# A change to a kernel

A Trainium2 kernel in raw Bass. Each change is traced through the code before it is run; then its result is given, and at the end why.

## The inputs

From the reference program:

~~~python
kernel_name = 'mk_prb_d1_jaxref_r8_3bb996'
_drawn_inputs = setup_inputs
def setup_inputs(seed: int=0):
    np.random.seed(seed)
    _w = jnp.asarray
    def _L0_attn_setup():
        import jax, jax.numpy as jnp
        import numpy as np
        H = 8
        LN_EPS = 1e-05
        key = jax.random.key(seed)
        ks = jax.random.split(key, 4)
        B, S, D = (4, 256, 128)
        x = jax.random.normal(ks[0], (B, S, D), dtype=jnp.float32)
        sc = 1.0 / np.sqrt(D)
        Wq = jax.random.normal(ks[1], (D, D), dtype=jnp.float32) * sc
        Wk = jax.random.normal(ks[2], (D, D), dtype=jnp.float32) * sc
        Wv = jax.random.normal(ks[3], (D, D * H), dtype=jnp.float32) * sc
        return {'x': x, 'Wq': Wq, 'bq': jnp.zeros((D,), jnp.float32), 'Wk': Wk, 'bk': jnp.zeros((D,), jnp.float32), 'Wv': Wv, 'bv': jnp.zeros((D * H,), jnp.float32), 'gamma': jnp.ones((D,), jnp.float32), 'beta': jnp.zeros((D,), jnp.float32)}
    _L0_attn_in = _L0_attn_setup()
    def _L0_ffn_setup():
        import jax, jax.numpy as jnp
        import numpy as np
        key = jax.random.key(seed)
        k_x, k_W, k_b, k_ids, k_w = jax.random.split(key, 5)
        N_ADAPTERS, D_OUT, D_IN = (32, 128, 128)
        B, S = (2, 256)
        K = 8
        x = jax.random.normal(k_x, (B, S, D_IN), dtype=jnp.float32)
        W = jax.random.normal(k_W, (N_ADAPTERS, D_OUT, D_IN), dtype=jnp.float32)
        b = jax.random.normal(k_b, (N_ADAPTERS, D_OUT), dtype=jnp.float32)
        ids = jax.random.randint(k_ids, (K,), 0, N_ADAPTERS, dtype=jnp.int64)
        weights = jax.random.uniform(k_w, (K,), dtype=jnp.float32)
        return {'x': x, 'W': W, 'b': b, 'ids': ids, 'weights': weights}
    _L0_ffn_in = _L0_ffn_setup()
    _d = {'L0_attn_x': _L0_attn_in['x'], 'L0_attn_Wq': _L0_attn_in['Wq'], 'L0_attn_bq': _L0_attn_in['bq'], 'L0_attn_Wk': _L0_attn_in['Wk'], 'L0_attn_bk': _L0_attn_in['bk'], 'L0_attn_Wv': _L0_attn_in['Wv'], 'L0_attn_bv': _L0_attn_in['bv'], 'L0_attn_gamma': _L0_attn_in['gamma'], 'L0_attn_beta': _L0_attn_in['beta'], 'L0_ffn_W': _L0_ffn_in['W'], 'L0_ffn_b': _L0_ffn_in['b'], 'L0_ffn_ids': _L0_ffn_in['ids'], 'L0_ffn_weights': _L0_ffn_in['weights']}
    _x0 = _d['L0_attn_x']
    _d['L0_attn_x'] = jax.random.normal(jax.random.fold_in(jax.random.key(seed), 1), (16, 256, 128), dtype=_x0.dtype)
    del _x0
    return _d
def setup_inputs(seed=0):
    import zlib
    import numpy as np
    out = dict(_drawn_inputs(seed))
    spreads = {'L0_attn_bq': (0.0, 0.8),
     'L0_attn_bk': (0.0, 0.8),
     'L0_attn_bv': (0.0, 0.493),
     'L0_attn_gamma': (1.0, 0.6),
     'L0_attn_beta': (0.0, 0.546)}
    factors = {}
    for name, (base, spread) in spreads.items():
        noise = np.random.default_rng([zlib.crc32(name.encode()), seed]).standard_normal(out[name].shape)
        drawn = base * np.exp(spread * noise) if base else spread * noise
        out[name] = jnp.asarray(drawn.astype(out[name].dtype))
    for name, factor in factors.items():
        out[name] = (out[name] * factor).astype(out[name].dtype)
    return out
~~~

## The kernel

This version passes the check below. Parts that the changes do not touch are left out, as marked.

~~~python
from contextlib import ExitStack
import concourse.bass as bass
from concourse import mybir
F32 = mybir.dt.float32
BF16 = mybir.dt.bfloat16
I32 = mybir.dt.int32
ALU = mybir.AluOpType
ACT = mybir.ActivationFunctionType
AX = mybir.AxisListType
P = 128
EPS = 1e-5
LEAD_PROJ, LEAD_VALUES = 4, 1
FIRST_SCORES, LEAD_SCORES = 10, 14
STACKS, TOKENS, VALUES, PARTS = 5, 7, 6, 4
EARLY_Z, MIDDLE_Z, EARLY_SPLIT, EARLY_QK = 2, 4, 1, 4
def build(nc, x, Wq, bq, Wk, bk, Wv, bv, gamma, beta, W, b, ids, weights, out):
    B, S, D = x.shape
    HG = Wv.shape[1]
    H = HG // D
    DK = D // H
    G = D // H
    K = ids.shape[0]
    N_AD = W.shape[0]
    TT = S // P
    NT = B * TT
    C = D // G
    A = S // C
    STACK = 6 * DK
    ROWS = STACK + 2
    HALF = H // 2
    SCALE = float(DK) ** -0.5
    assert D == P and A == 32 and G * C == D and HALF * A == P
    PAIRS = [(0, 3), (1, 4), (2, 5), (1, 3), (2, 4), (2, 3)]
    COPIES = 2 * len(PAIRS)
    x_tiles = x.rearrange("b (t p) d -> p (b t) d", p=P)
    out_tiles = out.rearrange("b (t p) d -> p (b t) d", p=P)
    with ExitStack() as ctx:
        def sb(name, shape, dt=F32):
            return ctx.enter_context(nc.sbuf_tensor(name, shape, dt))
        def ps(name, shape, dt=F32):
            return ctx.enter_context(nc.psum_tensor(name, shape, dt))
        def sem(name):
            return ctx.enter_context(nc.semaphore(name))
# ... lines 44 to 104 left out
        ROOTS = 2 * 5 * TT
# ... lines 106 to 110 left out
        def qk_bank(n):
            return vy_ps if n < EARLY_QK and n % 2 else qk_ps
        x_loaded = [sem(f"x_loaded{i}") for i in range(5)]
        ids_loaded, which_loaded, qk_loaded, wv_loaded = sem("ids_loaded"), sem("which_loaded"), sem("qk_loaded"), sem("wv_loaded")
# ... lines 115 to 123 left out
        bias_in_psum, vbias_ready = sem("bias_in_psum"), sem("vbias_ready")
        mixed_in_psum, mixed_in_sbuf = sem("mixed_in_psum"), sem("mixed_in_sbuf")
        value_weights_ready, out_bias_ready = sem("value_weights_ready"), sem("out_bias_ready")
        centered_ready = sem("centered_ready")
        z_early, z_middle, z_late = sem("z_early"), sem("z_middle"), sem("z_late")
        zt_in_psum, zt_in_sbuf = sem("zt_in_psum"), sem("zt_in_sbuf")
        qk_in_psum, qk_in_sbuf = sem("qk_in_psum"), sem("qk_in_sbuf")
        split_early, split_late = sem("split_early"), sem("split_late")
        stack_loaded = [sem(f"stack_loaded{i}") for i in range(STACKS)]
        rows_loaded = [sem(f"rows_loaded{i}") for i in range(STACKS)]
        max_scores, max_done = sem("max_scores"), sem("max_done")
        nmax_in_psum, high_ready, low_ready = sem("nmax_in_psum"), sem("high_ready"), sem("low_ready")
        exp_scores, exp_done, out_in_psum = sem("exp_scores"), sem("exp_done"), sem("out_in_psum")
        vy_in_psum, values_ready, adapters_ready = sem("vy_in_psum"), sem("values_ready"), sem("adapters_ready")
        att_ready, rden_ready, normed_ready = sem("att_ready"), sem("rden_ready"), sem("normed_ready")
        summed_ready, result_ready = sem("summed_ready"), sem("result_ready")
        stored = [sem(f"stored{i}") for i in range(2)]
        def release(engine, semaphore, value):
            if value > 0:
                engine.wait_ge(semaphore, value)
        def z_done(engine, n):
            if n < EARLY_Z:
                engine.wait_ge(z_early, TT * (n + 1))
            elif n < MIDDLE_Z:
                engine.wait_ge(z_middle, TT * (n + 1 - EARLY_Z))
            else:
                engine.wait_ge(z_late, TT * (n + 1 - MIDDLE_Z))
        def split_done(engine, n, step):
            if n < EARLY_SPLIT:
                engine.wait_ge(split_early, 4 * n + step + 1)
            else:
                engine.wait_ge(split_late, 3 * (n - EARLY_SPLIT) + step)
        def copied(engine, n):
            if n >= 0:
                engine.wait_ge(stack_loaded[n % STACKS], 16 * COPIES * (n // STACKS + 1))
        def copy_parts(engine, n, part):
            side = 0 if part < 3 else 1
            for group, pair in enumerate(PAIRS):
                if pair[side] == part:
                    engine.dma_start(stack[DK * group:DK * (group + 1), n % STACKS, side, :, :].rearrange("k h s -> k (h s)"),
                                     parts[:, n % PARTS, part, :]).then_inc(stack_loaded[n % STACKS], 16)
        def rows_done(engine, n):
            if n >= 0:
                engine.wait_ge(rows_loaded[n % STACKS], 32 * (n // STACKS + 1))
        STATS = [(0, TT), (TT, 2 * TT), (2 * TT, 5 * TT), (5 * TT, 10 * TT), (10 * TT, NT)]
        ROOT_GROUPS = 3
        def group_of(n):
            return max(g for g, (lo, hi) in enumerate(STATS) if lo <= n * TT)
        def scores_before(t):
            return min(B * H, t + 1 + LEAD_SCORES, FIRST_SCORES + 3 * (t + 1) // 2)
        def ahead(t):
            return range(scores_before(t - 1) if t else FIRST_SCORES, scores_before(t)) if t < B * H else range(0)
        def last_scored(t):
            return [n for n in range(1, B) if H * n + H - 1 in ahead(t)] if 0 <= t < B * H else []
        def load_adapters(engine, lo, hi):
            engine.wait_ge(which_loaded, 16)
            for k in range(lo, hi):
                which = engine.value_load(ids_sb[0:1, k:k + 1], min_val=0, max_val=N_AD - 1)
                engine.dma_start(wsel[:, k, :], W[bass.ds(which, 1)].rearrange("n o i -> o (n i)"))\
                      .then_inc(adapters_loaded, 16)
        block = ctx.enter_context(nc.Block())
        @block.sync
        def _(sp):
            def load_tokens(part):
                lo, hi = STATS[part]
                sp.dma_start(x_sb[:, lo:hi, :], x_tiles[:, lo:hi, :]).then_inc(x_loaded[part], 16)
            def copy(n, *which):
                if n < B:
                    release(sp, exp_scores, (n - STACKS + 1) * H)
                    for part in which:
                        if part in (2, 3):
                            sp.wait_ge(qk_in_sbuf, 2 * n + part - 1)
                        else:
                            split_done(sp, n, 2 if part in (1, 4) else 3)
                        copy_parts(sp, n, part)
            def write_rows(n):
                s = n % STACKS
                sp.wait_ge(high_ready, n + 1)
                sp.dma_start(stack[STACK:STACK + 1, s, 0, :, :].rearrange("r h s -> r (h s)"),
                             nmax_high[:, n % 2, :]).then_inc(rows_loaded[s], 16)
                sp.wait_ge(low_ready, n + 1)
                sp.dma_start(stack[STACK + 1:ROWS, s, 0, :, :].rearrange("r h s -> r (h s)"),
                             nmax_low[:, n % 2, :]).then_inc(rows_loaded[s], 16)
            def store(n):
                if 0 <= n:
                    sp.wait_ge(result_ready, n + 1)
                    sp.dma_start(out_tiles[:, n * TT:(n + 1) * TT, :], result[:, n % 2, :, :])\
                      .then_inc(stored[n % 2], 16)
            load_tokens(0)
            sp.dma_start(wq_sb[:, :], Wq).then_inc(qk_loaded, 16)
            sp.dma_start(wk_sb[:, :], Wk).then_inc(qk_loaded, 16)
            load_tokens(1)
            for side, bias in enumerate((bq, bk)):
                sp.dma_start(bqk_col[:, side:side + 1], bias.rearrange("(p a) -> p a", a=1)).then_inc(bias_loaded, 16)
            load_tokens(2)
            sp.dma_start(wv_sb[:, :], Wv).then_inc(wv_loaded, 16)
            load_adapters(sp, 0, 5)
            copy(0, 2, 1, 0)
            load_adapters(sp, 6, 7)
            load_tokens(3)
            sp.wait_ge(ones_set, 1)
            sp.dma_start(stack[STACK:ROWS, :, 1, :, :].rearrange("r s h n -> r s (h n)"), ones_bf[:, :])\
              .then_inc(ones_rows, 16)
            copy(1, 2, 3)
            copy(1, 1, 4, 0, 5)
            copy(2, 2, 3)
            load_tokens(4)
            write_rows(0)
            copy(2, 1, 4, 0, 5)
            for i in range(0, B + 1):
                copy(i + LEAD_PROJ - 1, 2, 3)
                store(i - 1)
                if i + 1 < B:
                    write_rows(i + 1)
                copy(i + LEAD_PROJ - 1, 1, 4, 0, 5)
            for q in stored:
                sp.wait_ge(q, 16 * B // 2)
        @block.gpsimd
        def _(pool):
            pool.memset(ident[:, :], 0.0).then_inc(pool_setup, 1)
            pool.memset(zeros[:, :], 0.0).then_inc(pool_setup, 1)
            pool.wait_ge(pool_setup, 2)
            pool.affine_select(out=ident[:, :], in_=ident[:, :], compare_op=ALU.not_equal, fill=1.0, base=0,
                               pattern=[[-1, P]], channel_multiplier=1).then_inc(ident_ready, 1)
            pool.wait_ge(ident_ready, 1)
            pool.tensor_copy(ident_bf[:, :], ident[:, :]).then_inc(ident_ready, 1)
            pool.tensor_copy(to_rows[:, :].rearrange("p (k h) -> p k h", k=DK),
                             ident[:, :].rearrange("p (h k) -> p k h", k=DK)).then_inc(order_ready, 1)
            pool.memset(ones_bf[:, :].bitcast(F32), 1.0 + 0.0019378662109375).then_inc(ones_set, 1)
            pool.memset(values[:, :, :, :, G:2 * G], 1.0).then_inc(pool_setup, 1)
            def diagonals():
                pool.wait_ge(mix_loaded, 32)
                pool.tensor_tensor(mix_ident[:, :, :], ident[:, :].rearrange("p (a d) -> p a d", a=1).to_broadcast([P, K, P]),
                                   mix_all[:, :].rearrange("p (k a) -> p k a", a=1).to_broadcast([P, K, P]), ALU.mult)\
                    .then_inc(diagonals_ready, 1)
            def sum_in_halves(summand, totals, semaphore):
                for done, total in enumerate(totals):
                    half = total.shape[2]
                    if done:
                        pool.wait_ge(semaphore, done)
                    pool.tensor_tensor(total, summand[:, :, 0:half], summand[:, :, half:2 * half], ALU.add)\
                        .then_inc(semaphore, 1)
                    summand = total
            def value_weights():
                pool.wait_ge(wv_loaded, 16)
                sum_in_halves(wv_sb[:, :].rearrange("p (n j) -> p n j", j=H),
                              (wv_four[:, :, :], wv_two[:, :, :], wv_sum[:, :].rearrange("p (n a) -> p n a", a=1)), wv_summed)
            def value_biases():
                pool.wait_ge(bv_loaded, 16)
                sum_in_halves(bv_sb[:, :].rearrange("p (n j) -> p n j", n=1),
                              tuple(v[:, :].rearrange("p (n j) -> p n j", n=1) for v in (bv_four, bv_two, bv_sum)), bv_summed)
                pool.wait_ge(bv_summed, 3)
                pool.tensor_scalar(bv_diag[:, :], ident[:, :], bv_sum[:, :], None, ALU.mult)
                pool.wait_ge(bias_loaded, 48)
                pool.tensor_scalar(beta_bc[:, :], ident_bf[:, :], 0.0, beta_col[:, :], ALU.mult, ALU.add)
                pool.tensor_scalar(mix_rows[:, :], ident_bf[0:K, :], 0.0, mix_col[:, :], ALU.mult, ALU.add)\
                    .then_inc(vbias_ready, 1)
            def normalize(n):
                if MIDDLE_Z <= n < B:
                    pool.wait_ge(rstd_ready, 1 + group_of(n))
                    release(pool, zt_in_psum, n - 3)
                    for t in range(TT):
                        tile = n * TT + t
                        pool.tensor_scalar(z[:, n % 4, t, :], x_sb[:, tile, :], mean_var[:, tile * 2:tile * 2 + 1],
                                           rstd[:, 1, tile:tile + 1], ALU.subtract, ALU.mult).then_inc(z_late, 1)
            def split(n):
                if EARLY_SPLIT <= n < B:
                    done = 3 * (n - EARLY_SPLIT)
                    qk_n, rest_n = qk32[:, n % PARTS, :, :], rest[:, n % 2, :, :]
                    low, middle, high = parts[:, n % PARTS, 0:6:5, :], parts[:, n % PARTS, 1:5:3, :], parts[:, n % PARTS, 2:4, :]
                    pool.wait_ge(qk_in_sbuf, 2 * n + 2)
                    pool.tensor_tensor(rest_n, qk_n, high, ALU.subtract).then_inc(split_late, 1)
                    pool.wait_ge(split_late, done + 1)
                    pool.tensor_copy(middle, rest_n).then_inc(split_late, 1)
                    pool.wait_ge(split_late, done + 2)
                    pool.tensor_tensor(low, rest_n, middle, ALU.subtract).then_inc(split_late, 1)
            def divide(n):
                if 0 <= n < B:
                    pool.wait_ge(rden_ready, n + 1)
                    pool.tensor_tensor(
                        normed[:, n % 2, :, :].rearrange("p t (c g) -> p (t c) g", g=G),
                        att[:, n % 2, :, :, 0:G].rearrange("p t c g -> p (t c) g"),
                        rden[:, n % 2, :, :].rearrange("p t (c a) -> p (t c) a", a=1).to_broadcast([P, TT * C, G]),
                        ALU.mult).then_inc(normed_ready, 1)
                    pool.wait_ge(normed_ready, n + 1)
                    pool.wait_ge(summed_ready, n + 1)
                    release(pool, stored[n % 2], 16 * (n // 2))
                    pool.tensor_tensor(result[:, n % 2, :, :].rearrange("p t d -> p (t d)"),
                                       normed[:, n % 2, :, :].rearrange("p t d -> p (t d)"),
                                       summed[:, n % 2, :, :].rearrange("p t d -> p (t d)"), ALU.add)\
                        .then_inc(result_ready, 1)
            def add_tokens(n):
                if 0 <= n < B:
                    pool.wait_ge(adapters_ready, TT * (n + 1))
                    release(pool, result_ready, n - 1)
                    pool.tensor_tensor(summed[:, n % 2, :, :].rearrange("p t d -> p (t d)"),
                                       adapters[:, n % VALUES, :, :].rearrange("p t d -> p (t d)"),
                                       x_flat[:, n * TT * D:(n + 1) * TT * D], ALU.add).then_inc(summed_ready, 1)
            def output_bias():
                pool.wait_ge(mixed_in_sbuf, 3)
                for t in range(TT):
                    last = pool.tensor_tensor(
                        out_bias[:, t, :].rearrange("p (c g) -> p c g", g=G),
                        adapter_bias[:, :].rearrange("p (c g) -> p c g", g=G),
                        value_bias[:, t:t + 1, :].to_broadcast([P, C, G]), ALU.add)
                last.then_inc(out_bias_ready, 1)
            steps = [0]
            def reciprocal_roots(group):
                lo, hi = STATS[group]
                v, y, h, t = var_in[:, :, lo:hi], rstd[:, :, lo:hi], minus_half[:, :, lo:hi], step[:, :, lo:hi]
                def link(ins):
                    steps[0] += 1
                    ins.then_inc(newton_done, 1)
                    pool.wait_ge(newton_done, steps[0])
                pool.wait_ge(seed_ready, group - ROOT_GROUPS + 1)
                pool.tensor_scalar(h, v, -0.5, None, ALU.mult)
                for last in (False, False, True):
                    link(pool.tensor_tensor(t, y, y, ALU.mult))
                    link(pool.tensor_tensor(t, t, h, ALU.mult))
                    link(pool.tensor_scalar(t, t, 1.5, None, ALU.add))
                    if last:
                        pool.tensor_tensor(y, y, t, ALU.mult).then_inc(rstd_ready, 1)
                        pool.wait_ge(rstd_ready, group + 1)
                    else:
                        link(pool.tensor_tensor(y, y, t, ALU.mult))
                link(pool.tensor_tensor(t[:, 1, :], v[:, 1, :], y[:, 1, :], ALU.mult))
                pool.tensor_tensor(ratio[:, lo:hi], t[:, 1, :], y[:, 0, :], ALU.mult).then_inc(ratio_ready, 1)
            pool.wait_ge(z_early, TT)
            diagonals()
            pool.wait_ge(ids_loaded, 16)
            pool.indirect_dma_start(bsel[:, :], None, b, bass.IndirectOffsetOnAxis(ap=ids_col[:, 0:1], axis=0))\
                .then_inc(abias_loaded, 16)
            pool.wait_ge(z_early, TT * EARLY_Z)
            value_weights()
            value_biases()
            split(1)
            normalize(4)
            split(2)
            output_bias()
            reciprocal_roots(ROOT_GROUPS)
            for i in range(0, B + 1):
                divide(i - 1)
                split(i + LEAD_PROJ - 1)
                add_tokens(i)
                if i == 4:
                    reciprocal_roots(ROOT_GROUPS + 1)
                normalize(i + LEAD_PROJ + 1)
        @block.scalar
        def _(act):
            act.dma_start(beta_col[:, :], beta.rearrange("(p a) -> p a", a=1)).then_inc(bias_loaded, 16)
            act.dma_start(gamma_col[:, :], gamma.rearrange("(p a) -> p a", a=1)).then_inc(qk_loaded, 16)
            act.dma_start(ids_sb[:, :], ids.rearrange("(a k) -> a k", a=1)).then_inc(which_loaded, 16)
            act.wait_ge(ones_ready, 1)
            nc.scalar.activation(warm[:, 0:1], ones[:, 0:1], ACT.Sqrt)
            act.dma_start(mix_all[:, :], weights.rearrange("(a k) -> a k", a=1).to_broadcast([P, K]))\
               .then_inc(mix_loaded, 16)
            act.dma_start(ids_col[:, :], ids.rearrange("(k a) -> k a", a=1)).then_inc(ids_loaded, 16)
            def roots(group):
                lo, hi = STATS[group]
                act.wait_ge(var_ready, 2 * group + 2)
                nc.scalar.activation(std0_ps[:, :, lo:hi], var_ps[:, :, lo:hi], ACT.Sqrt).then_inc(std_ready, 1)
            def weights_in_order():
                act.wait_ge(qk_loaded, 48)
                for w, scaled in ((wq_sb, wqg), (wk_sb, wkg)):
                    nc.scalar.activation(scaled[:, :].rearrange("p (k h) -> p k h", k=DK),
                                         w[:, :].rearrange("p (h k) -> p k h", k=DK), ACT.Copy, scale=gamma_col[:, :])\
                        .then_inc(weights_ready, 1)
            def negated_means(group):
                lo, hi = STATS[group]
                nc.scalar.activation(neg_mean[:, lo:hi], mean_var[:, :].rearrange("p (n a) -> p n a", a=2)[:, lo:hi, 0],
                                     ACT.Copy, scale=-1.0).then_inc(centered_ready, 1)
            def normalize(n):
                m = n - EARLY_Z
                act.wait_ge(rstd_ready, 1 + group_of(n))
                act.wait_ge(centered_ready, 1 + m)
                for t in range(TT):
                    tile = n * TT + t
                    last = nc.scalar.activation(centered[:, m % 2, t, :], x_sb[:, tile, :], ACT.Identity,
                                                bias=neg_mean[:, tile:tile + 1])
                last.then_inc(centered_ready, 1)
                act.wait_ge(centered_ready, 2 + m)
                for t in range(TT):
                    tile = n * TT + t
                    nc.scalar.activation(z[:, n % 4, t, :], centered[:, m % 2, t, :], ACT.Copy,
                                         scale=rstd[:, 1, tile:tile + 1]).then_inc(z_middle, 1)
            def mixed():
                act.wait_ge(mixed_in_psum, 2)
                nc.scalar.activation(w_vy[:, D:2 * D], adapt_ps, ACT.Copy).then_inc(mixed_in_sbuf, 1)
            def mixed_biases():
                nc.scalar.activation(adapter_bias[:, :], abias_ps, ACT.Copy).then_inc(mixed_in_sbuf, 1)
                for t in range(TT):
                    for j in range(HALF):
                        q, head = slice(A * j, A * j + A), (t * HALF + j) * G
                        last = nc.scalar.activation(value_bias[q, t, :], vbias_ps[q, head:head + G], ACT.Copy)
                last.then_inc(mixed_in_sbuf, 1)
            def exponential(n, u):
                if 0 <= n < B:
                    act.wait_ge(exp_scores, n * H + u + 1)
                    if u % HALF == 0:
                        release(act, out_in_psum, 2 * n + u // HALF - 1)
                    nc.scalar.activation(probs[:, u, :, :], exp_ps[u % 2][:, :, :], ACT.Exp, scale=SCALE)\
                        .then_inc(exp_done, 1)
            def tokens(n):
                if n < B:
                    act.wait_ge(zt_in_psum, n + 1)
                    release(act, vy_in_psum, n - TOKENS + 1)
                    nc.scalar.activation(zt_sb[:, n % TOKENS, :], zt_ps[:, 0:S], ACT.Copy).then_inc(zt_in_sbuf, 1)
            def queries_keys(n, side):
                if n < B:
                    if side == 0:
                        act.wait_ge(qk_in_psum, n + 1)
                        copied(act, n - PARTS)
                        if n == 0:
                            act.wait_ge(bias_ready, 1)
                    bias = bias_qk[:, side:side + 1]
                    made = qk_bank(n)[:, side, :]
                    if n >= EARLY_SPLIT:
                        nc.scalar.activation(qk32[:, n % PARTS, side, :], made, ACT.Identity, bias=bias)
                    nc.scalar.activation(parts[:, n % PARTS, 2 + side, :], made, ACT.Identity, bias=bias)\
                        .then_inc(qk_in_sbuf, 1)
            def maxima(n):
                if 0 <= n < B:
                    act.wait_ge(nmax_in_psum, n + 1)
                    rows_done(act, n - 2)
                    nc.scalar.activation(nmax_high[:, n % 2, :], nmax_ps, ACT.Copy).then_inc(high_ready, 1)
            def value_columns(n):
                if 0 <= n < B:
                    act.wait_ge(vy_in_psum, n + 1)
                    release(act, out_in_psum, 2 * (n - VALUES) + 2)
                    if n == 0:
                        act.wait_ge(pool_setup, 3)
                    for t in range(TT):
                        last = nc.scalar.activation(values[:, n % VALUES, t, :, 0:G],
                                                    vy_ps[:, t, 0:D].rearrange("p (h g) -> p h g", g=G), ACT.Copy)
                    last.then_inc(values_ready, 1)
            roots(0)
            weights_in_order()
            act.dma_start(mix_col[:, :], weights.rearrange("(k a) -> k a", a=1)).then_inc(mix_loaded, 16)
            load_adapters(act, 5, 6)
            tokens(0)
            act.dma_start(bv_sb[:, :], bv.rearrange("(n j) -> n j", j=H)).then_inc(bv_loaded, 16)
            roots(1)
            queries_keys(0, 0)
            queries_keys(0, 1)
            act.wait_ge(qk_in_sbuf, 2)
            copy_parts(act, 0, 3)
            tokens(1)
            split_done(act, 0, 2)
            copy_parts(act, 0, 4)
            split_done(act, 0, 3)
            copy_parts(act, 0, 5)
            queries_keys(1, 0)
            queries_keys(1, 1)
            load_adapters(act, 7, K)
            roots(2)
            negated_means(2)
            normalize(2)
            normalize(3)
            nc.scalar.activation(warm[:, 1:2], ones[:, 0:1], ACT.Exp)
            tokens(2)
            tokens(3)
            queries_keys(2, 0)
            queries_keys(2, 1)
            maxima(0)
            mixed()
            queries_keys(3, 0)
            queries_keys(3, 1)
            mixed_biases()
            for i in range(0, B + 1):
                for u in range(H):
                    exponential(i, u)
                    if u == 2:
                        tokens(i + LEAD_PROJ)
                    for n in last_scored(i * H + u - 1):
                        maxima(n)
                    if (i, u) == (0, 1):
                        value_columns(0)
                    if u == 3:
                        value_columns(i + LEAD_VALUES)
                    if u >= 6:
                        queries_keys(i + LEAD_PROJ, u - 6)
        @block.vector
        def _(dve):
            done = [0]
            def link(ins):
                done[0] += 1
                ins.then_inc(dve_setup, 1)
                dve.wait_ge(dve_setup, done[0])
            mv = mean_var[:, :].rearrange("p (n a) -> p n a", a=2)
            def tile_statistics(lo, hi):
                for n in range(lo, hi):
                    last = nc.vector.bn_stats(bn[:, n, :], x_sb[:, n, :])
                link(last)
                for n in range(lo, hi):
                    last = nc.vector.bn_aggr(mv[:, n, :], bn[:, n, :])
                link(last)
            def variances(group):
                lo, hi = STATS[group]
                made = var_ps if group < ROOT_GROUPS else var_in
                nc.vector.tensor_scalar(made[:, 0, lo:hi], mv[:, lo:hi, 1], EPS, None, ALU.add).then_inc(var_ready, 1)
                nc.vector.tensor_scalar(made[:, 1, lo:hi], mv[:, lo:hi, 1], 1.0 + EPS, EPS * EPS,
                                        ALU.mult, ALU.add).then_inc(var_ready, 1)
            def deviations(group):
                lo, hi = STATS[group]
                v, s0, s1 = (a[:, :, lo:hi] for a in (var_ps, std0_ps, std_ps))
                r0, h1 = rstd0[:, :, lo:hi], half_std[:, :, lo:hi]
                dve.wait_ge(std_ready, group + 1)
                link(nc.vector.reciprocal(r0, s0))
                link(nc.vector.scalar_tensor_tensor(h1, v, 0.5, r0, ALU.mult, ALU.mult))
                link(nc.vector.scalar_tensor_tensor(s1, s0, 0.5, h1, ALU.mult, ALU.add))
                nc.vector.reciprocal(rstd[:, :, lo:hi], s1).then_inc(rstd_ready, 1)
                dve.wait_ge(rstd_ready, group + 1)
            def seeds(group):
                lo, hi = STATS[group]
                dve.wait_ge(var_ready, 2 * group + 2)
                link(nc.vector.tensor_scalar(rstd[:, :, lo:hi].bitcast(I32), var_in[:, :, lo:hi].bitcast(I32), 1, None,
                                             ALU.logical_shift_right))
                nc.vector.tensor_scalar(rstd[:, :, lo:hi].bitcast(I32), rstd[:, :, lo:hi].bitcast(I32), -1, 0x5f3759df,
                                        ALU.mult, ALU.add).then_inc(seed_ready, 1)
            def ratios():
                hi = STATS[ROOT_GROUPS][0]
                link(nc.vector.tensor_tensor(ratio[:, 0:hi], std_ps[:, 1, 0:hi], rstd[:, 0, 0:hi], ALU.mult))
            def normalize(n):
                for t in range(TT):
                    tile = n * TT + t
                    nc.vector.tensor_scalar(z[:, n % 4, t, :], x_sb[:, tile, :], mean_var[:, tile * 2:tile * 2 + 1],
                                            rstd[:, 1, tile:tile + 1], ALU.subtract, ALU.mult).then_inc(z_early, 1)
            def split(n):
                low, middle, high = parts[:, n, 0:6:5, :], parts[:, n, 1:5:3, :], parts[:, n, 2:4, :]
                dve.wait_ge(qk_in_sbuf, 2 * n + 2)
                for side in range(2):
                    nc.vector.scalar_tensor_tensor(rest_ps[:, side, :], qk_bank(n)[:, side, :], bias_qk[:, side:side + 1],
                                                   parts[:, n, 2 + side, :], ALU.add, ALU.subtract).then_inc(split_early, 1)
                dve.wait_ge(split_early, 4 * n + 2)
                nc.vector.tensor_copy(middle, rest_ps[:, :, :]).then_inc(split_early, 1)
                dve.wait_ge(split_early, 4 * n + 3)
                nc.vector.tensor_tensor(low, rest_ps[:, :, :], middle, ALU.subtract).then_inc(split_early, 1)
            def bias_in_order_of_heads():
                dve.wait_ge(bias_heads_in_psum, 1)
                nc.vector.tensor_tensor(bias_heads[:, :], bias_heads_ps, bqk_col[:, :], ALU.add)\
                    .then_inc(bias_heads_ready, 1)
            def biases():
                dve.wait_ge(bias_in_psum, 1)
                nc.vector.tensor_copy(bias_qk[:, :], bias_ps).then_inc(bias_ready, 1)
            def value_weights():
                dve.wait_ge(wv_summed, 3)
                nc.vector.tensor_scalar(w_vy[:, 0:D], wv_sum[:, :], gamma_col[:, :], None, ALU.mult)\
                    .then_inc(value_weights_ready, 1)
            def maximum(m):
                n, u = m // H, m % H
                if u == 0:
                    release(dve, nmax_in_psum, n - 1)
                dve.wait_ge(max_scores, m + 1)
                nc.vector.tensor_reduce(nmax[:, n % 2, u * TT:(u + 1) * TT], max_ps[u % 2][:, :, :], AX.X,
                                        ALU.max, negate=True).then_inc(max_done, 1)
            def maxima_low(n):
                dve.wait_ge(high_ready, n + 1)
                rows_done(dve, n - 2)
                nc.vector.tensor_tensor(nmax_low[:, n % 2, :], nmax_ps, nmax_high[:, n % 2, :], ALU.subtract)\
                    .then_inc(low_ready, 1)
            def mixture(n):
                if 0 <= n < B:
                    if n == 0:
                        dve.wait_ge(out_bias_ready, 1)
                    group = group_of(n)
                    if group >= ROOT_GROUPS and STATS[group][0] == n * TT:
                        dve.wait_ge(ratio_ready, group - ROOT_GROUPS + 1)
                    dve.wait_ge(values_ready, n + 1)
                    release(dve, summed_ready, n - VALUES + 1)
                    for t in range(TT):
                        tile = n * TT + t
                        nc.vector.scalar_tensor_tensor(adapters[:, n % VALUES, t, :], vy_ps[:, t, D:2 * D],
                                                       ratio[:, tile:tile + 1], out_bias[:, t, :],
                                                       ALU.mult, ALU.add).then_inc(adapters_ready, 1)
            def attended(n):
                if 0 <= n < B:
                    dve.wait_ge(out_in_psum, 2 * n + 2)
                    release(dve, normed_ready, n - 1)
                    nc.vector.transpose(att[:, n % 2, :, :, :].rearrange("p t c g -> p (t c) g"),
                                        out_ps[:, :].rearrange("p (t a c) -> p t c a", t=TT, c=C))\
                        .then_inc(att_ready, 1)
            def denominators(n):
                if 0 <= n < B:
                    dve.wait_ge(att_ready, n + 1)
                    nc.vector.reciprocal(rden[:, n % 2, :, :], att[:, n % 2, :, :, G]).then_inc(rden_ready, 1)
            nc.vector.memset(ones[:, :], 1.0).then_inc(ones_ready, 1)
            dve.wait_ge(x_loaded[0], 16)
            tile_statistics(*STATS[0])
            variances(0)
            deviations(0)
            normalize(0)
            dve.wait_ge(bias_loaded, 48)
            bias_in_order_of_heads()
            dve.wait_ge(x_loaded[1], 16)
            tile_statistics(*STATS[1])
            variances(1)
            biases()
            deviations(1)
            normalize(1)
            split(0)
            dve.wait_ge(x_loaded[2], 16)
            tile_statistics(*STATS[2])
            variances(2)
            deviations(2)
            ratios()
            for m in range(H):
                maximum(m)
            value_weights()
            dve.wait_ge(x_loaded[3], 16)
            tile_statistics(STATS[3][0], STATS[3][0] + 4)
            maxima_low(0)
            tile_statistics(STATS[3][0] + 4, STATS[3][1])
            variances(3)
            seeds(3)
            for m in range(H, FIRST_SCORES):
                maximum(m)
            for i in range(0, B + 1):
                for u in range(H):
                    for m in ahead(i * H + u):
                        maximum(m)
                    for n in last_scored(i * H + u - 2):
                        maxima_low(n)
                    if u == 1:
                        attended(i - 1)
                        denominators(i - 1)
                    if (i, u) == (0, 2):
                        mixture(0)
                    if u == 5:
                        mixture(i + LEAD_VALUES)
                    if i in (1, 2, 3) and u == 6:
                        lo = STATS[4][0] + 4 * (i - 1)
                        if i == 1:
                            dve.wait_ge(x_loaded[4], 16)
                        tile_statistics(lo, lo + 4)
                        if i == 3:
                            variances(4)
                            seeds(4)
        @block.tensor
        def _(pe):
            issued = {"zt": 0, "nmax": 0}
            pe.wait_ge(ident_ready, 2)
            def keep_warm(count):
                for _ in range(count):
                    nc.tensor.matmul(max_ps[1][:, :, :].rearrange("p t s -> p (t s)"), ident_bf[:, :], zeros[:, :].bitcast(BF16), start=True, stop=True,
                                     skip_group_check=True)
            def bias_in_order_of_heads():
                pe.wait_ge(qk_loaded, 48)
                pe.wait_ge(bias_loaded, 48)
                nc.tensor.matmul(bias_heads_ps[:, 0:1], wq_sb[:, :], beta_col[:, :], start=True, stop=True)
                nc.tensor.matmul(bias_heads_ps[:, 1:2], wk_sb[:, :], beta_col[:, :], start=True, stop=True)\
                    .then_inc(bias_heads_in_psum, 1)
            def biases():
                pe.wait_ge(order_ready, 1)
                pe.wait_ge(bias_heads_ready, 1)
                nc.tensor.matmul(bias_ps, to_rows[:, :], bias_heads[:, :], start=True, stop=True).then_inc(bias_in_psum, 1)
            def mixed_biases():
                pe.wait_ge(abias_loaded, 16)
                pe.wait_ge(vbias_ready, 1)
                nc.tensor.matmul(abias_ps, mix_rows[:, :], bsel[:, :], start=True, stop=True)
                pe.wait_ge(wv_summed, 3)
                nc.tensor.matmul(vbias_ps, beta_bc[:, :], wv_sum[:, :], start=True, stop=False)
                nc.tensor.matmul(vbias_ps, ones[:, :], bv_diag[:, :], start=False, stop=True).then_inc(mixed_in_psum, 1)
            def mixing(lo, hi):
                if lo == 0:
                    pe.wait_ge(diagonals_ready, 1)
                    pe.wait_ge(adapters_loaded, 16 * K)
                for k in range(lo, hi):
                    last = nc.tensor.matmul(adapt_ps, wsel[:, k, :], mix_ident[:, k, :],
                                            start=(k == 0), stop=(k == K - 1))
                if hi == K:
                    last.then_inc(mixed_in_psum, 1)
            def score(m):
                n, u = m // H, m % H
                s = n % STACKS
                if u == 0:
                    copied(pe, n)
                release(pe, max_done, m - 1)
                for t in range(TT):
                    last = nc.tensor.matmul(max_ps[u % 2][:, t, :], stack[0:STACK, s, 0, u, t * P:(t + 1) * P],
                                            stack[0:STACK, s, 1, u, :], start=True, stop=True)
                last.then_inc(max_scores, 1)
            def shifted(n, u):
                if 0 <= n < B:
                    s = n % STACKS
                    if u == 0:
                        rows_done(pe, n)
                        if n == 0:
                            pe.wait_ge(ones_rows, 16)
                    release(pe, exp_done, n * H + u - 1)
                    for t in range(TT):
                        last = nc.tensor.matmul(exp_ps[u % 2][:, t, :], stack[:, s, 1, u, t * P:(t + 1) * P],
                                                stack[:, s, 0, u, :], start=True, stop=True)
                    last.then_inc(exp_scores, 1)
            def product(n, group):
                if 0 <= n < B:
                    pe.wait_ge(exp_done, n * H + (group + 1) * HALF)
                    if group == 0:
                        if n == 0:
                            pe.wait_ge(mixed_in_sbuf, 3)
                        pe.wait_ge(values_ready, n + 1)
                        release(pe, att_ready, n)
                    for t in range(TT):
                        for j in range(HALF):
                            u = group * HALF + j
                            last = nc.tensor.matmul(out_ps[j * A:(j + 1) * A, group * S:(group + 1) * S],
                                                    values[:, n % VALUES, t, u, :], probs[:, u, t, :],
                                                    start=(t == 0), stop=(t == TT - 1), skip_group_check=True)
                    last.then_inc(out_in_psum, 1)
            def transposes(n):
                if n < B:
                    z_done(pe, n)
                    release(pe, zt_in_sbuf, issued["zt"])
                    release(pe, low_ready, issued["nmax"])
                    for t in range(TT):
                        last = nc.tensor.transpose(zt_ps[:, t * P:(t + 1) * P], z[:, n % 4, t, :], ident[:, :])
                    last.then_inc(zt_in_psum, 1)
                    issued["zt"] += 1
            def maxima(n):
                pe.wait_ge(max_done, n * H + H)
                release(pe, zt_in_sbuf, issued["zt"])
                release(pe, low_ready, issued["nmax"])
                nc.tensor.transpose(nmax_ps, nmax[:, n % 2, :], ident[:, :]).then_inc(nmax_in_psum, 1)
                issued["nmax"] += 1
            def queries_keys(n):
                if n < B:
                    pe.wait_ge(zt_in_sbuf, n + 1)
                    if n == 0:
                        pe.wait_ge(weights_ready, 2)
                    if n == 2:
                        split_done(pe, 0, 1)
                    release(pe, qk_in_sbuf, 2 * (n - 1) if n <= EARLY_QK else 2 * n)
                    for side, w in enumerate((wqg, wkg)):
                        last = nc.tensor.matmul(qk_bank(n)[:, side, :], w[:, :], zt_sb[:, n % TOKENS, :],
                                                start=True, stop=True)
                    last.then_inc(qk_in_psum, 1)
            def values_adapters(n):
                if 0 <= n < B:
                    if n == 0:
                        pe.wait_ge(value_weights_ready, 1)
                        pe.wait_ge(mixed_in_sbuf, 1)
                        pe.wait_ge(qk_in_sbuf, 2 * EARLY_QK)
                    pe.wait_ge(zt_in_sbuf, n + 1)
                    release(pe, adapters_ready, n * TT)
                    for t in range(TT):
                        last = nc.tensor.matmul(vy_ps[:, t, :], zt_sb[:, n % TOKENS, t * P:(t + 1) * P], w_vy[:, :],
                                                start=True, stop=True)
                    last.then_inc(vy_in_psum, 1)
            keep_warm(8)
            bias_in_order_of_heads()
            keep_warm(2)
            transposes(0)
            biases()
            queries_keys(0)
            keep_warm(2)
            transposes(1)
            keep_warm(2)
            queries_keys(1)
            keep_warm(4)
            for m in range(3):
                score(m)
            mixed_biases()
            score(3)
            mixing(0, 2)
            score(4)
            transposes(2)
            score(5)
            mixing(2, 4)
            transposes(3)
            score(6)
            queries_keys(2)
            score(7)
            mixing(4, K)
            maxima(0)
            queries_keys(3)
            for m in range(H, FIRST_SCORES):
                score(m)
            for i in range(0, B + 1):
                for u in range(H):
                    for m in ahead(i * H + u):
                        score(m)
                    for n in last_scored(i * H + u - 2):
                        maxima(n)
                    shifted(i, u)
                    if (i, u) == (0, 0):
                        values_adapters(0)
                    if u == 1:
                        product(i - 1, 1)
                    if u == 2:
                        transposes(i + LEAD_PROJ)
                    if u == 3:
                        values_adapters(i + LEAD_VALUES)
                    if u == 5:
                        queries_keys(i + LEAD_PROJ)
                    if u == 6:
                        product(i, 0)
    return nc
_INS = ['L0_attn_x', 'L0_attn_Wq', 'L0_attn_bq', 'L0_attn_Wk', 'L0_attn_bk', 'L0_attn_Wv', 'L0_attn_bv',
        'L0_attn_gamma', 'L0_attn_beta', 'L0_ffn_W', 'L0_ffn_b', 'L0_ffn_ids', 'L0_ffn_weights']
_OUTS = [((16, 256, 128), 'float32')]
def kernel(**inputs):
    import numpy as _np
    import concourse.bacc as _bacc
    from concourse import mybir as _mybir
    from concourse.bass_utils import run_bass_kernel_spmd as _run
    nc = _bacc.Bacc("TRN2", target_bir_lowering=False, num_devices=1)
    arrays, args = {}, []
    for name in _INS:
        a = _np.ascontiguousarray(inputs[name])
        arrays[f"in_{name}_dram"] = a
        args.append(nc.dram_tensor(f"in_{name}_dram", a.shape, _mybir.dt.from_np(a.dtype), kind="ExternalInput").ap())
    for i, (shape, dtype) in enumerate(_OUTS):
        dt = _mybir.dt.from_np(_np.dtype(dtype))
        args.append(nc.dram_tensor(f"out_{i}_dram", shape, dt, kind="ExternalOutput").ap())
    build(nc, *args)
    r = _run(nc, [arrays], core_ids=[0])
    return r.results[0]["out_0_dram"]
~~~

## The check

Each version is built for the chip and then run in the instruction-level simulator with its race detector on. The run must end, and the outputs must be finite and agree with the reference within bounds. A version can fail by a data race, a semaphore race, a deadlock, NaN or inf, wrong values, a read of memory that it has not written, or a refusal by the build. The simulator fills memory that was never written with NaN and refuses most reads of bytes that still belong to an earlier tile. The race detector takes semaphore waits and drains, with what follows from them, as order. Queue order serves between TensorE's matmuls and transposes, except in the row-tile case below; on another engine it does not order a compute instruction's write after an earlier compute instruction's read, whatever the distance. It also counts as data races, when nothing orders them, two engines on one PSUM bank and 32-partition quadrant, reads included; two matmuls from different row tiles of one tiling mode into one bank and quadrant; and two Pool instructions in which different Q7 cores both read or both write the same 16 partitions, the cores being counted from each operand's start partition. A wait on an engine's compute instruction covers its earlier compute instructions. Most reads of SBUF or PSUM bytes last written under another tensor's name are refused, padding included.

## Change 1, to the kernel above

~~~diff
--- before.py
+++ after.py
@@ -170,7 +170,7 @@
         def group_of(n):
             return max(g for g, (lo, hi) in enumerate(STATS) if lo <= n * TT)
         def scores_before(t):
-            return min(B * H, t + 1 + LEAD_SCORES, FIRST_SCORES + 3 * (t + 1) // 2)
+            return min(B * H, t + 1 + LEAD_SCORES, FIRST_SCORES + 5 * (t + 1) // 4)
         def ahead(t):
             return range(scores_before(t - 1) if t else FIRST_SCORES, scores_before(t)) if t < B * H else range(0)
         def last_scored(t):
@@ -220,15 +220,15 @@
             load_adapters(sp, 0, 5)
             copy(0, 2, 1, 0)
             load_adapters(sp, 6, 7)
-            load_tokens(3)
             sp.wait_ge(ones_set, 1)
             sp.dma_start(stack[STACK:ROWS, :, 1, :, :].rearrange("r s h n -> r s (h n)"), ones_bf[:, :])\
               .then_inc(ones_rows, 16)
             copy(1, 2, 3)
+            load_tokens(3)
             copy(1, 1, 4, 0, 5)
+            write_rows(0)
             copy(2, 2, 3)
             load_tokens(4)
-            write_rows(0)
             copy(2, 1, 4, 0, 5)
             for i in range(0, B + 1):
                 copy(i + LEAD_PROJ - 1, 2, 3)
@@ -360,13 +360,12 @@
             normalize(4)
             split(2)
             output_bias()
-            reciprocal_roots(ROOT_GROUPS)
             for i in range(0, B + 1):
                 divide(i - 1)
                 split(i + LEAD_PROJ - 1)
                 add_tokens(i)
-                if i == 4:
-                    reciprocal_roots(ROOT_GROUPS + 1)
+                if i in (0, 4):
+                    reciprocal_roots(ROOT_GROUPS + i // 4)
                 normalize(i + LEAD_PROJ + 1)
         @block.scalar
         def _(act):
@@ -486,22 +485,20 @@
             queries_keys(2, 1)
             maxima(0)
             mixed()
-            queries_keys(3, 0)
-            queries_keys(3, 1)
             mixed_biases()
             for i in range(0, B + 1):
                 for u in range(H):
                     exponential(i, u)
-                    if u == 2:
+                    if u == 4:
                         tokens(i + LEAD_PROJ)
                     for n in last_scored(i * H + u - 1):
                         maxima(n)
-                    if (i, u) == (0, 1):
+                    if (i, u) == (0, 2):
                         value_columns(0)
                     if u == 3:
                         value_columns(i + LEAD_VALUES)
-                    if u >= 6:
-                        queries_keys(i + LEAD_PROJ, u - 6)
+                    if u < 2:
+                        queries_keys(i + LEAD_PROJ - 1, u)
         @block.vector
         def _(dve):
             done = [0]
@@ -632,9 +629,6 @@
             dve.wait_ge(x_loaded[3], 16)
             tile_statistics(STATS[3][0], STATS[3][0] + 4)
             maxima_low(0)
-            tile_statistics(STATS[3][0] + 4, STATS[3][1])
-            variances(3)
-            seeds(3)
             for m in range(H, FIRST_SCORES):
                 maximum(m)
             for i in range(0, B + 1):
@@ -643,13 +637,19 @@
                         maximum(m)
                     for n in last_scored(i * H + u - 2):
                         maxima_low(n)
-                    if u == 1:
+                    if u == 2:
                         attended(i - 1)
                         denominators(i - 1)
                     if (i, u) == (0, 2):
                         mixture(0)
-                    if u == 5:
+                    if u == 4:
                         mixture(i + LEAD_VALUES)
+                    if (i, u) == (0, 3):
+                        tile_statistics(STATS[3][0] + 4, STATS[3][0] + 7)
+                    if (i, u) == (0, 5):
+                        tile_statistics(STATS[3][0] + 7, STATS[3][1])
+                        variances(3)
+                        seeds(3)
                     if i in (1, 2, 3) and u == 6:
                         lo = STATS[4][0] + 4 * (i - 1)
                         if i == 1:
@@ -794,7 +794,6 @@
             score(7)
             mixing(4, K)
             maxima(0)
-            queries_keys(3)
             for m in range(H, FIRST_SCORES):
                 score(m)
             for i in range(0, B + 1):
@@ -805,17 +804,19 @@
                         maxima(n)
                     shifted(i, u)
                     if (i, u) == (0, 0):
+                        queries_keys(3)
+                    if (i, u) == (0, 1):
                         values_adapters(0)
                     if u == 1:
                         product(i - 1, 1)
                     if u == 2:
+                        values_adapters(i + LEAD_VALUES)
+                    if u == 4:
                         transposes(i + LEAD_PROJ)
-                    if u == 3:
-                        values_adapters(i + LEAD_VALUES)
-                    if u == 5:
-                        queries_keys(i + LEAD_PROJ)
                     if u == 6:
                         product(i, 0)
+                    if u == 7:
+                        queries_keys(i + LEAD_PROJ)
     return nc
 _INS = ['L0_attn_x', 'L0_attn_Wq', 'L0_attn_bq', 'L0_attn_Wk', 'L0_attn_bk', 'L0_attn_Wv', 'L0_attn_bv',
         'L0_attn_gamma', 'L0_attn_beta', 'L0_ffn_W', 'L0_ffn_b', 'L0_ffn_ids', 'L0_ffn_weights']
~~~

### Trace

**Step 1. Hunks in order.**
- `scores_before`: slope 3/2 becomes 5/4. This moves `score`, `maximum` and `last_scored` (`max_ps`, `nmax`, `nmax_ps`).
- SP: `load_tokens(3)` goes after `copy(1, 2, 3)`; `write_rows(0)` goes before `copy(2, 2, 3)`.
- Pool: `reciprocal_roots(3)` moves from before the loop to i=0, after `add_tokens(0)` (`rstd`, `ratio`, `newton_done`).
- ACT: `queries_keys(3)` leaves the prologue. In the loop, tokens go to u=4, `value_columns(0)` to (0,2), and `queries_keys(i+3)` to u=0,1.
- DVE: the rest of group 3's statistics goes to (0,3) and (0,5); `attended` to u=2; `mixture(i+1)` to u=4.
- PE: `queries_keys(3)` to (0,0), `values_adapters(0)` to (0,1), `values_adapters(i+1)` to u=2, transposes to u=4, `queries_keys(i+4)` to u=7.

**Step 2. The score schedule.** With t=8i+u, `scores_before` for t=0..7 is 11, 12, 13, 15, 16, 17, 18, 20. The cap t+15 takes over near t=16. Every score from 10 to 127 is issued once; 127 comes at t=113. The last scores fall as follows: 15 at t=4, 23 at t=11, 31 at t=17, then 8n+7 at t=8n-7. PE and DVE iterate the same `ahead(t)`, so `max_scores` and `max_done` agree.

**Step 3. Can ACT wait at t+1 for a PE transpose issued at t+2?** For n=1, ACT's `maxima(1)` is at t=5 and PE's is at t=6, ahead of `shifted(0,6)`. PE needs `max_done` 16 (`maximum(15)`, DVE t=4), `low_ready` 1, and `zt_in_sbuf` 5, since `transposes(4)` was issued at u=4. `tokens(4)` is on ACT at u=4, before `maxima(1)`. For n=2, ACT is at (1,4), where `if u == 4: tokens` stands textually before the `maxima` loop, and PE is at (1,5) needing `zt_in_sbuf` 6. That order is the tight one, and it holds. For n=3, ACT is at (2,2) and PE at (2,3), before the transposes of u=4. In steady state ACT is at (n-1,2) and PE at (n-1,3). No cycle arises.

**Step 4. First trip on PE.** At (0,0): score(10), `shifted(0,0)`, `queries_keys(3)`. The last waits `zt_in_sbuf` 4 (ACT prologue) and `qk_in_sbuf` 2*(3-1)=4, and it writes `vy_ps`. ACT at u=0,1 waits `qk_in_psum` 4 and raises `qk_in_sbuf` to 8. PE at (0,1) issues `shifted(0,1)` and then `values_adapters(0)`, which waits `qk_in_sbuf` 8. ACT reaches that after `exponential(0,1)`, whose score was issued first. So the write to `vy_ps` follows ACT's read.

**Step 5. `values_adapters(1)` at (0,2) beside `mixture(0)`.** PE waits `adapters_ready` 2. DVE at (0,2) first does `maximum(12)`, whose score precedes on PE, then waits `out_bias_ready` and `values_ready` 1. `value_columns(0)` follows `exponential(0,2)`, and `shifted(0,2)` stands before `values_adapters(1)`. `out_bias_ready` needs `mixed_in_sbuf` 3, which ACT raises before its loop. The chain runs through. ACT and DVE read the bank in turn, because `mixture` waits `values_ready`.

**Step 6. Does the removed prologue call drop an order on `exp_ps`?** `queries_keys(3)` used to put waits for `zt_in_sbuf` 4 and `qk_in_sbuf` 4 before `shifted(0,0)`. PE's `maxima(0)` already waits `zt_in_sbuf` 4. score(8) waits `copied(1)`, and those copies follow `qk_in_sbuf` 4. What else shares each bank is in left-out lines and cannot be read; the order known at `shifted(0,0)` is no weaker than before.

**Step 7. `qk_ps` and SBUF reuse.** `queries_keys(4)` at (0,7) waits `qk_in_sbuf` 6, so ACT has read n=2 from `qk_ps`; n=5 at (1,7) waits 10, reached at ACT (1,1). `parts` and `qk32` at n=4 wait `copied(0)`; those copies follow `split_done` step 3. `zt_sb` slot n%7 waits `vy_in_psum` n-6, and `queries_keys(n-7)` precedes that on the TensorE queue.

**Step 8. Pool at i=0.** `split(3)` waits `qk_in_sbuf` 8 (ACT (0,1)). `add_tokens(0)` waits `adapters_ready` 2 (DVE (0,2)). `reciprocal_roots(3)` waits `seed_ready` 1 (DVE (0,5)). DVE passes `mixture(1)` at (0,4) after `value_columns(1)` at ACT u=3, and `maximum(16)` after score(16). None of these waits on Pool's later work. `normalize(5)` then waits `rstd_ready` 4, reached by three DVE increments plus one from Pool, and feeds `transposes(5)` at (1,4). For i=4, `ROOT_GROUPS + 4//4` is 4, with seeds from (3,6); `normalize(10)` comes at i=5.

**Step 9. Statistics.** Group 3 is tiles 10..20: 10..14 in the prologue, 14..17 at (0,3), 17..20 at (0,5). There is no gap. Each call ends in `link`, a real semaphore wait; the Trainium skill's VectorE page says the pipeline flush does not by itself make a same-engine read-after-write safe. `seeds(3)` waits `var_ready` 8, four groups of two. `ratio` for tile 10 is first read by `mixture(5)` at (4,4), behind `ratio_ready` 1.

**Step 10. SP order.** `maxima_low(0)` on DVE follows the wait on `x_loaded[3]`. `load_tokens(3)` now waits for `qk_in_sbuf` 4, ACT prologue work that needs nothing from group 3. `write_rows(0)` waits `high_ready` 1 and `low_ready` 1, which need scores 0..7 only, not the copies of n=2. `copy(2, ...)` after it is first needed by score(16) at t=5, and `split(2)` precedes Pool's loop. Score(24) at t=11 needs `copy(3)`, queued after `write_rows(1)`, whose PE part is t=6. Score(32) at t=18 needs `copy(4)`, behind `store(0)` (DVE (1,2)) and `write_rows(2)` (t=13). Steady score(8n) at (n-2,2) needs SP trip n-3, closed by `write_rows(n-2)` at (n-3,3).

**Step 11. Output path.** `product(i-1,1)` at (i,1) precedes `attended(i-1)` at (i,2). `product(i,0)` at u=6 waits `att_ready` i. `exponential(i,4)` waits `out_in_psum` 2i, met at (i,1). `att` waits `normed_ready` n-1. In the last trip i=16, `attended(15)` and `store(15)` run and everything with n≥16 is skipped; `queries_keys` on ACT covers n=3..15, matching PE.

**Step 12. The shared bank of `zt_ps` and `nmax_ps`, if they share one.** Both PE writers wait `zt_in_sbuf` and `low_ready` for all earlier issues. ACT's token read and DVE's `maxima_low` therefore cannot overlap, wherever u=4 falls relative to the maxima.

**Step 13. Weighing.** No cycle, lost wait or altered arithmetic was found. The riskiest new access is PE's `values_adapters(0)` write into `vy_ps` right after the later `queries_keys(3)`; it is closed by `pe.wait_ge(qk_in_sbuf, 2 * EARLY_QK)`. The tightest order is `tokens` before `maxima` at ACT (1,4). What remains is bank sharing in the left-out lines. The forecast is a pass.

Verdict before the run: it passes the check (chance of passing: 88 in 100).

### Result

The version passed the check.

## Why change 1 passed

A near version deadlocked:

~~~text
DeadlockException: Deadlock detected!
simulate(): machine quiescent with 6 timeline(s) still parked — deadlock:
  Core 0: ACT waits for PE, PE waits for ACT.
  Core 0: ACT is stuck at I-1090 (EventSemaphore, just before kernel.py:447): nmax_in_psum (Sem162) is 2 and must be >= 3. PE I-2401 (Matmult, kernel.py:745) would add 1, but comes 1 instruction after I-2400, where PE is stuck; 13 more instructions would add to it.
  Core 0: PE is stuck at I-2400 (EventSemaphore, just before kernel.py:745): zt_in_sbuf (Sem145) is 5 and must be >= 6. ACT I-1093 (Activation, kernel.py:429) would add 1, but comes 2 instructions after I-1090, where ACT is stuck; 10 more instructions would add to it.
[cut]
~~~

From that version to this one:

~~~diff
--- before.py
+++ after.py
@@ -227,7 +227,7 @@
             load_tokens(3)
             copy(1, 1, 4, 0, 5)
+            write_rows(0)
             copy(2, 2, 3)
             load_tokens(4)
-            write_rows(0)
             copy(2, 1, 4, 0, 5)
             for i in range(0, B + 1):
@@ -490,4 +490,6 @@
                 for u in range(H):
                     exponential(i, u)
+                    if u == 4:
+                        tokens(i + LEAD_PROJ)
                     for n in last_scored(i * H + u - 1):
                         maxima(n)
@@ -496,6 +498,4 @@
                     if u == 3:
                         value_columns(i + LEAD_VALUES)
-                    if u == 4:
-                        tokens(i + LEAD_PROJ)
                     if u < 2:
                         queries_keys(i + LEAD_PROJ - 1, u)
~~~

The rule comes from the code: ACT and PE execute their waits in program order, so ACT must not wait for a PE instruction that itself waits for later ACT work.

With `FIRST_SCORES + 5 * (t + 1) // 4`, score 23 is issued at t=11. ACT therefore calls `maxima(2)` at t=12, that is (1,4), and PE at t=13, that is (1,5). PE has issued `transposes(5)` at (1,4), so its `maxima` runs `release(pe, zt_in_sbuf, issued["zt"])` with the value 6. The sixth increment is ACT's `tokens(5)`, now also at (1,4). Here `if u == 4: tokens(i + LEAD_PROJ)` stands before the `last_scored` loop, so ACT supplies it before waiting for `nmax_in_psum` 3.

In the near version `tokens` came after that loop. The message shows the pair: ACT I-1090 has `nmax_in_psum` 2 and needs 3; PE I-2400 has `zt_in_sbuf` 5 and needs 6, which ACT I-1093 would add, two instructions after I-1090. The kernel before the change had the same protection: `tokens` at u=2, textually ahead of `maxima(2)`, which also fell at (1,2). The other calls are apart: n=1 on ACT at (0,5), and from n=3 on at (n-1,2), before that trip's transposes.

On a chip. No chip run of this version is shown, and a pass in the simulator leaves that open.

The trace in hindsight. The forecast was right. Step 3 decided it: it placed ACT's `maxima(2)` at (1,4) and PE's at (1,5), named `zt_in_sbuf` 6 and rested on the textual order, which the near version's deadlock confirms with the same values. Steps 6 and 12 touched PSUM bank sharing in left-out lines; the pass settles for the simulator that no bank conflict was reported. Step 13 ranked `values_adapters(0)` as the riskiest access; its wait `2 * EARLY_QK` is real, but the run shows the order of `tokens` and `maxima` was the place where a near edit broke. Whether dropping the wait for 8 would fail is not run.

To carry over. When a change moves a call between loop trips or alters a lead schedule, recompute for every trip where two engines' mutual waits meet, and check the textual order inside a trip where both calls land.
